# A change to a kernel

A Trainium2 kernel in raw Bass. Each change is traced through the code before it is run; then its result is given, and at the end why.

## The inputs

The reference program's inputs, by name, type and shape:

~~~text
x: float32 [2, 256, 128]
ctx_1024: float32 [2, 512, 128]
L0_xattn_sa_ln_g: float32 [128]
L0_xattn_sa_ln_b: float32 [128]
L0_xattn_sa_in_w: float32 [384, 128]
L0_xattn_sa_in_b: float32 [384]
L0_xattn_sa_out_w: float32 [128, 128]
L0_xattn_sa_out_b: float32 [128]
L0_xattn_ca_q_ln_g: float32 [128]
L0_xattn_ca_q_ln_b: float32 [128]
L0_xattn_ca_kv_ln_g: float32 [128]
L0_xattn_ca_kv_ln_b: float32 [128]
L0_xattn_ca_in_w: float32 [384, 128]
L0_xattn_ca_in_b: float32 [384]
L0_xattn_ca_out_w: float32 [128, 128]
L0_xattn_ca_out_b: float32 [128]
L0_xattn_moe_ln_g: float32 [128]
L0_xattn_moe_ln_b: float32 [128]
L0_xattn_router_w: float32 [8, 128]
L0_xattn_router_b: float32 [8]
L0_xattn_e_fc1_w: float32 [8, 512, 128]
L0_xattn_e_fc1_b: float32 [8, 512]
L0_xattn_e_fc2_w: float32 [8, 128, 512]
L0_xattn_e_fc2_b: float32 [8, 128]
~~~

## The kernel

This version passes the check below. Parts that the changes do not touch are left out, as marked.

~~~python
from contextlib import ExitStack
import numpy as np
import concourse.bass as bass
from concourse import mybir
F32 = mybir.dt.float32
F32R = mybir.dt.float32r
BF16 = mybir.dt.bfloat16
ALU = mybir.AluOpType
ACT = mybir.ActivationFunctionType
AXX = mybir.AxisListType.X
D, H, E, DFF, B = 128, 16, 8, 512, 2
DH = D // H
L, S = 256, 512
EPS = 1e-5
SCALE = DH ** -0.5
NC1 = DFF // D
QT = L // 128
NP_TILES = 16
SLOTS = 9
ONES_PAIR = float(np.array([0x3F803F80], np.uint32).view(np.float32)[0])
MAXROW = SLOTS * DH
(SA_G, SA_B, CQ_G, CQ_B, CKV_G, CKV_B, MOE_G, MOE_B, SA_BQ, SA_BK, CA_BQ, CA_BK, FC1_B) = range(13)
NCOLS = FC1_B + E * NC1
SQ, SK, SV, SO, CQ, CK, CV, CO = range(8)
SA_BV, SA_BO, CA_BV, CA_BO = range(4)
PASS1 = (0, 16, 32, 48, 80, 96, 112, 128)
PASS2 = (26, 44, 60, 76, 104, 120, 136, 152)
M_LAG = 2
V_LAG = 3
CTX = ((2, 10, 12, 16, 20), (52, 56, 60, 64, 68))
OUT = (21, 23, 25, 28, 29, 31)
OUT_LATE = (21, 23, 25, 27, 27, 29, 31, 31, 33, 35)
OUT_LAST = (19, 20, 21, 22, 22, 23, 24, 24, 25, 26)
DVE_LAG = {"qk": 0, "ck": 1, "cv": 1, "cq": 1, "oT": 1, "op": 1, "rt": 1, "wT": 1}
S1_BANKS, S2_BANKS = 2, 3
N_STEPS = PASS2[7] + 19
def nbk(u):
    return 1 if u < 4 else 2
BASE = [0, 8, 16, 24, 32, 48, 64, 80, 96]
AFTER = {t: [] for t in range(-1, N_STEPS + 17)}
AFTER[-1] = [("xT", 0), ("qk", 0), ("xT", 1), ("qk", 1), ("v", 0), ("v", 1)]
for _u in range(8):
    AFTER[PASS1[_u] + 15 + M_LAG].append(("m", _u))
for _b in range(B):
    for _t, _x in zip(CTX[_b], ("cs", "cn", "cT", "ck", "cv")):
        AFTER[_t].append((_x, _b))
for _u in range(8):
    for _t, _x in (zip(OUT, ("oT", "aT", "op", "yn", "yT", "cq")) if _u < 4 else
                   zip(OUT_LATE if _u < 7 else OUT_LAST, ("oT", "aT", "op", "wn", "wT", "rt", "ex", "rg", "gT", "b2"))):
        AFTER[PASS2[_u] + _t].append((_x, _u))
for _n in range(E * B):
    AFTER[N_STEPS + _n].append(("e", _n))
AFTER_DVE = {t: [x for s in AFTER for x in AFTER[s] if s + (DVE_LAG.get(x[0], 0) if 0 <= s < N_STEPS - 4 else 0) == t]
             for t in AFTER}
MISC = {x: n for n, x in enumerate(
    x for t in AFTER for x in AFTER[t] if x[0] not in ("cs", "cn", "yn", "wn", "ex", "rg", "e"))}
SPLITS = [x for x in MISC if x[0] in ("qk", "ck", "cq")]
PARTS = [sum(2 if x[0] == "qk" else 1 for x in SPLITS[:j]) for j in range(len(SPLITS) + 1)]
NORMS = [("x", 0), ("x", 1)] + [
    {"cs": ("c", x[1]), "op": ("y" if x[1] < 4 else "w", x[1] % 4)}[x[0]]
    for t in AFTER for x in AFTER[t] if x[0] in ("cs", "op")]
NORM_TILES = {"x": QT, "c": S // 128, "y": 1, "w": 1}
def pass1_at(t):
    return next(((u, t - PASS1[u]) for u in range(8) if 0 <= t - PASS1[u] < H), None)
def pass2_at(t):
    return next(((u, t - PASS2[u]) for u in range(8) if 0 <= t - PASS2[u] < H), None)
def av_at(t):
    return next(((u, g) for u in range(8) for g in range(4) if t == PASS2[u] + 4 * g + 3 + V_LAG), None)
def xattn_moe(nc, x, ctx_in, attn_w, cols, rows, rb, w1, w2, rw, b2, ident, tri, out):
    with ExitStack() as stack:
        def sb(name, shape, dt=F32):
            return stack.enter_context(nc.sbuf_tensor(name, shape, dt))
        def ps(name, shape, dt=F32):
            return stack.enter_context(nc.psum_tensor(name, shape, dt))
        def sem(name):
            return stack.enter_context(nc.semaphore(name))
        x_sb = sb("x_sb", [128, B * QT, D])
        c_sb = sb("c_sb", [128, B * 4, D])
        aw = sb("aw", [128, 8, D])
        col = sb("col", [128, NCOLS])
# ... lines 81 to 95 left out
        mhalf = sb("mhalf", [128, 4])
        z_lat = sb("z_lat", [128, B * QT, D])
        zx = zy = z_lat
        zc = c_sb
        xT = sb("xT", [128, B, L])
        cT = sb("cT", [128, B, S])
        yT = wT = xT
        wT_hi = sb("wT_hi", [128, B, L], F32R)
        wT_lo = sb("wT_lo", [128, B, L], F32R)
        v_self = sb("v_self", [128, B, 2, H, DH + 1])
        v_cross = sb("v_cross", [128, B, 4, H, DH + 1])
        part_q = sb("part_q", [128, 2 * B, 3, 128], BF16)
        part_k = sb("part_k", [128, B, 3, S], BF16)
        part_ks, part_kc = part_k[:, :, :, 0:L], part_k
        rest = sb("rest", [128, 512])
        q_op = sb("q_op", [128, 4, H, 128], BF16)
        k_self = sb("k_self", [128, B, H, L], BF16)
        k_cross = sb("k_cross", [128, B, H, S], BF16)
        negmax = sb("negmax", [128, 2, H])
        negmax_parts = sb("negmax_parts", [128, 2, 2, H], BF16)
        negmaxT = sb("negmaxT", [2 * H, 2, 128], BF16)
        probs = sb("probs", [128, NP_TILES, 512])
        av_sb = sb("av_sb", [128, 4, 128])
# ... lines 119 to 131 left out
        ex = sb("ex", [128, E])
# ... lines 133 to 138 left out
        s2 = ps("s2", [128, S2_BANKS, 512])
        avp = ps("avp", [128, 512])
        misc = ps("misc", [128, 2, 512])
        score_banks = [s1[:, k, :] for k in range(S1_BANKS)] + [s2[:, k, :] for k in range(S2_BANKS)]
        fc1_ring, fc2_ring = score_banks[0:4], [avp[:, :], score_banks[4]]
        scr_q = nc.dram_tensor("scr_q", [8, 3, D, 128], BF16, kind="Internal").ap()
        scr_ks = nc.dram_tensor("scr_ks", [B, 3, D, L], BF16, kind="Internal").ap()
        scr_kc = nc.dram_tensor("scr_kc", [B, 3, D, S], BF16, kind="Internal").ap()
# ... lines 147 to 149 left out
        ld_w1 = [sem(f"ld_w1_{e}") for e in range(E)]
        ld_w2, ld_rw, ld_b2 = sem("ld_w2"), sem("ld_rw"), sem("ld_b2")
        w1_hi_ready, w1_ready, wT_ready = sem("w1_hi_ready"), sem("w1_ready"), sem("wT_ready")
        ld_id, ld_tri = sem("ld_id"), sem("ld_tri")
        idb_ready, mhalf_ready, v_ones, av_zero = sem("idb_ready"), sem("mhalf_ready"), sem("v_ones"), sem("av_zero")
        q_wiped = [sem(f"q_wiped{u}") for u in range(4)]
        k_wiped = [sem(f"k_wiped{k}") for k in range(4)]
        var_ready, rstd_ready = sem("var_ready"), sem("rstd_ready")
        z_ready = {n: sem(f"z{n[0]}{n[1]}") for n in NORMS}
        misc_full = [sem(f"misc_full{k}") for k in range(2)]
        misc_read = [sem(f"misc_read{k}") for k in range(2)]
        hi_ready, parts_ready = sem("hi_ready"), sem("parts_ready")
        q_stored = [sem(f"q_stored{k}") for k in range(len(SPLITS))]
        k_stored = [sem(f"k_stored{k}") for k in range(len(SPLITS))]
        q_ready = [sem(f"q_ready{u}") for u in range(8)]
        k_ready = [sem(f"k_ready{k}") for k in range(4)]
        s1_full, s1_read = sem("s1_full"), sem("s1_read")
        negmax_ready = sem("negmax_ready")
        max_rows = [sem(f"max_rows{u}") for u in range(8)]
        s2_full, probs_ready = sem("s2_full"), sem("probs_ready")
        av_full, av_read = sem("av_full"), sem("av_read")
        res_ready, res2_ready = sem("res_ready"), sem("res2_ready")
        shifted_ready, ex_ready, gates_ready = sem("shifted_ready"), sem("ex_ready"), sem("gates_ready")
        fc1_full, gelu_ready, fc2_full, acc_step = sem("fc1_full"), sem("gelu_ready"), sem("fc2_full"), sem("acc_step")
        stored = sem("stored")
        dve_own = sem("dve_own")
        def bank(item):
            return MISC[item] % 2
        def wait_full(eng, item):
            eng.wait_ge(misc_full[bank(item)], MISC[item] // 2 + 1)
        def wait_free(eng, item):
            if MISC[item] // 2 > 0:
                eng.wait_ge(misc_read[bank(item)], MISC[item] // 2)
        def wait_read(eng, item):
            eng.wait_ge(misc_read[bank(item)], MISC[item] // 2 + 1)
        def parts_of(item):
            kind, idx = item
            tiles = lambda m: m[:, 0:L].rearrange("p (t c) -> p t c", c=128)
            if kind == "qk":
                return [(lambda m: m[:, L:2 * L], lambda t: part_ks[:, idx, t, :], SA_BK),
                        (tiles, lambda t: part_q[:, QT * idx:QT * (idx + 1), t, :], SA_BQ)]
            if kind == "ck":
                return [(lambda m: m[:, 0:S], lambda t: part_kc[:, idx, t, :], CA_BK)]
            return [(lambda m: m[:, 0:128], lambda t: part_q[:, idx, t, :], CA_BQ)]
        block = stack.enter_context(nc.Block())
        @block.sync
        def _(sp):
            tok = x.rearrange("(t p) d -> p t d", p=128)
            ctok = ctx_in.rearrange("(t p) d -> p t d", p=128)
            for b in range(B):
                sp.dma_start(x_sb[:, QT * b:QT * (b + 1), :], tok[:, QT * b:QT * (b + 1), :]).then_inc(ld_x[b], 16)
                if b == 0:
                    sp.dma_start(idf[:, :], ident).then_inc(ld_id, 16)
                    sp.dma_start(col[:, :], cols).then_inc(ld_col, 16)
                    sp.dma_start(aw[:, 0:4, :], attn_w[:, 0:4, :]).then_inc(ld_aw, 16)
            sp.dma_start(c_sb[:, 0:4, :], ctok[:, 0:4, :]).then_inc(ld_c[0], 16)
            sp.dma_start(row[:, :, :], rows.unsqueeze(0).broadcast_to([128, 4, D])).then_inc(ld_row, 16)
            sp.dma_start(aw[:, 4:8, :], attn_w[:, 4:8, :]).then_inc(ld_aw2, 16)
            experts_asked = 0
            for j, item in enumerate(SPLITS):
                kind, idx = item
                units = [QT * idx, QT * idx + 1] if kind == "qk" else [4 + idx] if kind == "cq" else []
                keys = {"qk": (scr_ks, part_ks, k_self, 0), "ck": (scr_kc, part_kc, k_cross, 2)}.get(kind)
                if keys:
                    scr, part, op, base = keys
                    sp.wait_ge(parts_ready, PARTS[j] + 1)
                    sp.dma_start(scr[idx].rearrange("t p c -> p t c"), part[:, idx]).then_inc(k_stored[j], 16)
                if units:
                    first = units[0]
                    sp.wait_ge(parts_ready, PARTS[j + 1])
                    sp.dma_start(scr_q[first:first + len(units)].rearrange("u t p c -> p u t c"),
                                 part_q[:, first % 4:first % 4 + len(units)]).then_inc(q_stored[j], 16)
                if keys:
                    sp.wait_ge(k_stored[j], 16)
                    sp.wait_ge(k_wiped[base + idx], 1)
                    for t in range(3):
                        src = scr[idx, t].rearrange("(d h) c -> d (h c)", d=DH)
                        sp.dma_start(op[3 * DH * t:3 * DH * (t + 1), idx],
                                     src.unsqueeze(0).broadcast_to([3, DH, src.shape[-1]])
                                     ).then_inc(k_ready[base + idx], 16)
                for u in units:
                    sp.wait_ge(q_stored[j], 16)
                    sp.wait_ge(q_wiped[u % 4], 1)
                    src = scr_q[u].rearrange("t (d h) c -> (t d) (h c)", d=DH)
                    sp.dma_start(q_op[0:MAXROW, u % 4], src.unsqueeze(0).broadcast_to([3, 3 * DH, H * 128])
                                 ).then_inc(q_ready[u], 16)
                if kind == "ck" and idx == 0:
                    sp.dma_start(c_sb[:, 4:8, :], ctok[:, 4:8, :]).then_inc(ld_c[1], 16)
                    sp.dma_start(rb_bc[:, :], rb.unsqueeze(0).broadcast_to([128, E])).then_inc(ld_rb, 16)
                    sp.dma_start(tri_sb[:, :, :], tri).then_inc(ld_tri, 16)
                    sp.dma_start(rw_sb[:, :], rw).then_inc(ld_rw, 16)
                    sp.dma_start(b2_sb[:, :], b2).then_inc(ld_b2, 16)
                if kind == "cq":
                    for e in range(2 * idx, 2 * idx + 2):
                        if e >= 2:
                            sp.wait_ge(w1_ready, e - 1)
                        sp.dma_start(w1_sb[:, e % 2], w1[:, e]).then_inc(ld_w1[e], 16)
                        sp.dma_start(w2_sb[:, e], w2[:, e]).then_inc(ld_w2, 16)
            out_t = out.rearrange("(t p) d -> p t d", p=128)
            for b in range(B):
                sp.wait_ge(acc_step, E * (b + 1))
                sp.dma_start(out_t[:, QT * b:QT * (b + 1), :], acc[:, QT * b:QT * (b + 1), :]).then_inc(stored, 16)
            sp.wait_ge(stored, 16 * B)
        @block.gpsimd
        def _(pool):
            def power(n):
                w = NORM_TILES[NORMS[n][0]]
                pool.wait_ge(var_ready, n + 1)
                nc.gpsimd.tensor_tensor(rstd[:, n, 0:w], veps[:, n, 0:w], mhalf[:, 0:w], ALU.pow).then_inc(rstd_ready, 1)
            def cut_w1(e):
                pool.wait_ge(ld_w1[e], 16)
                nc.gpsimd.tensor_scalar(w1_hi[:, e], w1_sb[:, e % 2], 1.0, 1.0, ALU.mult, ALU.mult).then_inc(w1_hi_ready, 1)
                pool.wait_ge(w1_hi_ready, e + 1)
                nc.gpsimd.tensor_tensor(w1_lo[:, e], w1_sb[:, e % 2], w1_hi[:, e].bitcast(F32), ALU.subtract).then_inc(w1_ready, 1)
            def wipe_q(u):
                nc.gpsimd.memset(q_op[:, u].bitcast(F32), 0.0).then_inc(q_wiped[u], 1)
            def wipe_k(blk):
                k = k_self[:, blk] if blk < 2 else k_cross[:, blk - 2]
                nc.gpsimd.memset(k.bitcast(F32), ONES_PAIR).then_inc(k_wiped[blk], 1)
            nc.gpsimd.memset(mhalf[:, :], -0.5).then_inc(mhalf_ready, 1)
            wipe_k(0)
            pool.wait_ge(mhalf_ready, 1)
            power(0)
            power(1)
            wipe_q(1)
            nc.gpsimd.memset(v_self[:], 1.0).then_inc(v_ones, 1)
            wipe_k(1)
            wipe_q(2)
            wipe_q(3)
            nc.gpsimd.memset(v_cross[:], 1.0).then_inc(v_ones, 1)
            wipe_k(2)
            pool.wait_ge(ld_row, 16)
            for b in range(B):
                pool.wait_ge(ld_x[b], 16)
            for t in range(B * QT):
                last = nc.gpsimd.tensor_tensor(res[:, t, :], x_sb[:, t, :], row[:, SA_BO, :], ALU.add)
            last.then_inc(res_ready, 1)
            power(2)
            wipe_k(3)
            for n in range(3, len(NORMS)):
                name, idx = NORMS[n]
                power(n)
                if name == "y":
                    wait_read(pool, ("op", idx))
                    nc.gpsimd.tensor_tensor(res2[:, idx, :], x1[:, idx, :], row[:, CA_BO, :], ALU.add).then_inc(res2_ready, 1)
                    if idx:
                        cut_w1(2 * idx - 2)
                        cut_w1(2 * idx - 1)
                    if idx == 3:
                        cut_w1(6)
                        cut_w1(7)
        @block.scalar
        def _(act):
            def identity(dst, src, bias, scale=1.0):
                return nc.scalar.activation(dst, src, ACT.Identity, bias=bias, scale=scale)
            def c(j):
                return col[:, j:j + 1]
            def extra(item):
                kind, idx = item[0], item[1]
                if kind == "ex":
                    act.wait_ge(shifted_ready, idx - 3)
                    nc.scalar.activation(ex[:, :], shifted[:, :], ACT.Exp).then_inc(ex_ready, 1)
                elif kind == "e":
                    gelus(idx)
                if kind in ("cs", "cn", "yn", "wn", "rt", "ex", "rg", "v", "cv", "op", "oT", "b2", "e"):
                    return
                wait_full(act, item)
                m = misc[:, bank(item), :]
                free = misc_read[bank(item)]
                if kind == "xT":
                    identity(xT[:, idx, :], m[:, 0:L], c(SA_B), c(SA_G)).then_inc(free, 1)
                elif kind == "cT":
                    identity(cT[:, idx, :], m[:, 0:S], c(CKV_B), c(CKV_G)).then_inc(free, 1)
                elif kind == "yT":
                    identity(yT[:, idx // 2, 128 * (idx % 2):128 * (idx % 2 + 1)], m[:, 0:128], c(CQ_B), c(CQ_G)).then_inc(free, 1)
                elif kind == "wT":
                    b, at = idx // 2 - 2, 128 * (idx % 2)
                    identity(wT_hi[:, b, at:at + 128], m[:, 0:128], c(MOE_B), c(MOE_G))
                    identity(wT[:, b, at:at + 128], m[:, 0:128], c(MOE_B), c(MOE_G)).then_inc(free, 1)
                elif kind in ("qk", "ck", "cq"):
                    if kind == "ck":
                        act.wait_ge(k_stored[SPLITS.index(("qk", idx))], 16)
                    elif kind == "cq":
                        act.wait_ge(q_stored[SPLITS.index(("qk", idx // 2))], 16)
                    for view, part, bias in parts_of(item):
                        last = identity(part(0), view(m), c(bias))
                    last.then_inc(hi_ready, 1)
                elif kind == "aT":
                    nc.scalar.copy(attnT[:, :], m[:, 0:128]).then_inc(free, 1)
                elif kind == "gT":
                    nc.scalar.copy(gatesT[:, idx - 4, :], m[0:E, 0:128]).then_inc(free, 1)
                elif kind == "m":
                    u = idx
                    if u >= 2:
                        act.wait_ge(max_rows[u - 2], 16)
                    nc.scalar.copy(negmaxT[:, u % 2, :], m.bitcast(BF16)[0:2 * H, 0:128]).then_inc(free, 1)
                    wait_read(act, item)
                    act.dma_start(q_op[MAXROW:MAXROW + 2, u % 4, :, :], negmaxT[:, u % 2, :]).then_inc(max_rows[u], 16)
            def gelus(n):
                e = n % E
                for cp in range(2):
                    act.wait_ge(fc1_full, 2 * n + cp + 1)
                    if n >= 3 and cp == 0:
                        act.wait_ge(fc2_full, n - 2)
                    for q in range(2):
                        k = 2 * cp + q
                        last = nc.scalar.activation(
                            probs[:, 2 * (n % 3) + cp, L * q:L * (q + 1)], fc1_ring[(2 * n + cp) % 4][:, L * q:L * (q + 1)],
                            ACT.Gelu, bias=c(FC1_B + e * NC1 + k))
                    last.then_inc(gelu_ready, 1)
            act.wait_ge(mhalf_ready, 1)
            nc.scalar.activation(warm[:, :], mhalf[:, 0:1], ACT.Exp)
            act.wait_ge(ld_col, 16)
            for item in AFTER[-1]:
                extra(item)
            for t in range(N_STEPS + B * E):
                if pass2_at(t):
                    u, h = pass2_at(t)
                    if nbk(u) == 2 or h % 2:
                        n = BASE[u] + h * nbk(u) // 2
                        act.wait_ge(s2_full, n + 1)
                        if n >= NP_TILES:
                            old = n - NP_TILES
                            ou = max(q for q in range(8) if BASE[q] <= old)
                            act.wait_ge(av_full, 4 * ou + (old - BASE[ou]) // (2 * nbk(ou)) + 1)
                        nc.scalar.activation(probs[:, n % NP_TILES, :], s2[:, n % S2_BANKS, :], ACT.Exp,
                                             scale=SCALE).then_inc(probs_ready, 1)
                if av_at(t) and av_at(t)[1] == 3:
                    u = av_at(t)[0]
                    act.wait_ge(av_full, 4 * (u + 1))
                    if u:
                        wait_full(act, ("oT", u - 1))
                    nc.scalar.copy(av_sb[:, :, :], avp[:, :].rearrange("p (g c) -> p g c", c=128)).then_inc(av_read, 1)
                for item in AFTER[t]:
                    extra(item)
        @block.vector
        def _(dve):
            own = [0]
            def link(ins):
                own[0] += 1
                ins.then_inc(dve_own, 1)
                dve.wait_ge(dve_own, own[0])
            def norm_stats(name, src):
                n, w = NORMS.index(name), NORM_TILES[name[0]]
                for t in range(w):
                    last = nc.vector.bn_stats(stats[:, t, :], src[:, t, :])
                link(last)
                for t in range(w):
                    last = nc.vector.bn_aggr(mv[:, n, t, :], stats[:, t, :])
                link(last)
                nc.vector.tensor_scalar_add(veps[:, n, 0:w], mv[:, n, 0:w, 1], EPS).then_inc(var_ready, 1)
            def norm(name, src, z):
                n, w = NORMS.index(name), NORM_TILES[name[0]]
                dve.wait_ge(rstd_ready, n + 1)
                for t in range(w):
                    last = nc.vector.tensor_scalar(z[:, t, :], src[:, t, :], mv[:, n, t, 0:1], rstd[:, n, t:t + 1],
                                                   ALU.subtract, ALU.mult)
                last.then_inc(z_ready[name], 1)
            def negmax_split(u):
                dve.wait_ge(s1_read, BASE[u + 1])
                if u >= 2:
                    wait_full(dve, ("m", u - 2))
                link(nc.vector.tensor_copy(negmax_parts[:, u % 2, 0, :], negmax[:, u % 2]))
                nc.vector.tensor_tensor(negmax_parts[:, u % 2, 1, :], negmax[:, u % 2],
                                        negmax_parts[:, u % 2, 0, :], ALU.subtract).then_inc(negmax_ready, 1)
            def split(item):
                j = SPLITS.index(item)
                m = misc[:, bank(item), :]
                wait_full(dve, item)
                dve.wait_ge(hi_ready, j + 1)
                for view, part, bias in parts_of(item):
                    last = nc.vector.scalar_tensor_tensor(view(rest), view(m), col[:, bias:bias + 1], part(0),
                                                          ALU.add, ALU.subtract)
                last.then_inc(misc_read[bank(item)], 1)
                wait_read(dve, item)
                for view, part, bias in parts_of(item):
                    link(nc.vector.tensor_copy(part(1), view(rest)))
                    last = nc.vector.tensor_tensor(part(2), view(rest), part(1), ALU.subtract)
                    last.then_inc(parts_ready, 1)
                dve.wait_ge(parts_ready, PARTS[j + 1])
            def values(item, v, bias):
                w = 2 if item[0] == "v" else 4
                wait_full(dve, item)
                for t in range(w):
                    last = nc.vector.tensor_tensor(
                        v[:, t, :, 0:DH], misc[:, bank(item), D * t:D * (t + 1)].rearrange("p (h d) -> p h d", d=DH),
                        row[:, bias, :].rearrange("p (h d) -> p h d", d=DH), ALU.add)
                last.then_inc(misc_read[bank(item)], 1)
            def rank_logits(item):
                wait_full(dve, item)
                nc.vector.tensor_tensor(lg[:, :], misc[:, bank(item), 0:E], rb_bc[:, :], ALU.add).then_inc(misc_read[bank(item)], 1)
                wait_read(dve, item)
                link(nc.vector.tensor_reduce(top[:, :], lg[:, :], AXX, ALU.max))
                nc.vector.tensor_scalar(shifted[:, :], lg[:, :], top[:, 0:1], None, ALU.subtract).then_inc(shifted_ready, 1)
                mine = lg[:, :].unsqueeze(2).broadcast_to([128, E, E])
                others = lg[:, :].unsqueeze(1).broadcast_to([128, E, E])
# ... lines 446 to 450 left out
            def set_gates(u):
                dve.wait_ge(ex_ready, u - 3)
                link(nc.vector.scalar_tensor_tensor(rank[:, :], rank[:, :], 1.5, ex[:, :], ALU.is_lt, ALU.mult))
                link(nc.vector.tensor_reduce(den[:, :], rank[:, :], AXX, ALU.add))
                link(nc.vector.reciprocal(den[:, :], den[:, :]))
                nc.vector.tensor_scalar(gates[:, u - 4, :], rank[:, :], den[:, 0:1], None, ALU.mult).then_inc(gates_ready, 1)
                dve.wait_ge(gates_ready, u - 3)
            def add_expert(n):
                b, e = divmod(n, E)
                dve.wait_ge(fc2_full, n + 1)
                for q in range(QT):
                    t = QT * b + q
                    last = nc.vector.scalar_tensor_tensor(acc[:, t, :], fc2_ring[n % 2][:, D * q:D * (q + 1)],
                                                          gates[:, t, e:e + 1], acc[:, t, :], ALU.mult, ALU.add)
                last.then_inc(acc_step, 1)
                dve.wait_ge(acc_step, n + 1)
            def extra(item):
                kind, idx = item[0], item[1]
                if kind == "cs":
                    dve.wait_ge(ld_c[idx], 16)
                    norm_stats(("c", idx), c_sb[:, 4 * idx:4 * idx + 4, :])
                elif kind == "cn":
                    norm(("c", idx), c_sb[:, 4 * idx:4 * idx + 4, :], zc[:, 4 * idx:4 * idx + 4, :])
                elif kind in ("qk", "ck", "cq"):
                    split(item)
                elif kind == "v":
                    dve.wait_ge(ld_row, 16)
                    dve.wait_ge(v_ones, 1)
                    values(item, v_self[:, idx], SA_BV)
                elif kind == "cv":
                    dve.wait_ge(v_ones, 2)
                    values(item, v_cross[:, idx], CA_BV)
                elif kind == "oT":
                    wait_full(dve, item)
                    o = misc[:, bank(item), :].rearrange("p (h c) -> p h c", c=32)
                    link(nc.vector.reciprocal(rsum[:, :], o[:, :, DH]))
                    if idx:
                        wait_full(dve, ("aT", idx - 1))
                    nc.vector.tensor_tensor(attn[:, :].rearrange("p (h d) -> p h d", d=DH), o[:, :, 0:DH],
                                            rsum[:, :].unsqueeze(2).broadcast_to([128, H, DH]),
                                            ALU.mult).then_inc(misc_read[bank(item)], 1)
                    wait_read(dve, item)
                elif kind == "op":
# ... lines 494 to 499 left out
                    nc.vector.tensor_tensor(x1[:, t, :], misc[:, bank(item), 0:128], res[:, t, :],
                                            ALU.add).then_inc(misc_read[bank(item)], 1)
                    wait_read(dve, item)
                    norm_stats(("y" if idx < 4 else "w", t), x1[:, t:t + 1, :])
# ... lines 504 to 508 left out
                elif kind == "wT":
                    wait_read(dve, item)
                    b, at = idx // 2 - 2, 128 * (idx % 2)
                    nc.vector.tensor_tensor(wT_lo[:, b, at:at + 128], wT[:, b, at:at + 128],
                                            wT_hi[:, b, at:at + 128].bitcast(F32), ALU.subtract).then_inc(wT_ready, 1)
                elif kind == "rt":
                    if idx == 4:
                        dve.wait_ge(ld_rb, 16)
                        dve.wait_ge(ld_tri, 16)
                    rank_logits(item)
                elif kind == "rg":
                    set_gates(idx)
                elif kind == "b2":
                    wait_full(dve, item)
                    t = idx - 4
                    nc.vector.tensor_tensor(acc[:, t, :], misc[:, bank(item), 0:D], x2[:, t, :],
                                            ALU.add).then_inc(misc_read[bank(item)], 1)
                    wait_read(dve, item)
                elif kind == "e" and idx:
                    add_expert(idx - 1)
            nc.vector.memset(avp[:, :], 0.0).then_inc(av_zero, 1)
            nc.vector.memset(q_op[:, 0], 0.0).then_inc(q_wiped[0], 1)
            for b in range(B):
                dve.wait_ge(ld_x[b], 16)
                norm_stats(("x", b), x_sb[:, QT * b:QT * (b + 1), :])
                if b == 0:
                    dve.wait_ge(ld_id, 16)
                    nc.vector.tensor_copy(idb[:, :], idf[:, :]).then_inc(idb_ready, 1)
                    norm(("x", b), x_sb[:, QT * b:QT * (b + 1), :], zx[:, QT * b:QT * (b + 1), :])
            norm(("x", 1), x_sb[:, QT:2 * QT, :], zx[:, QT:2 * QT, :])
            dve.wait_ge(ld_col, 16)
            for item in AFTER[-1]:
                extra(item)
            for t in range(N_STEPS + B * E):
# ... lines 543 to 560 left out
        def _(pe):
            def mm(dst, lhsT, rhs, start=True, stop=True):
                return nc.tensor.matmul(dst, lhsT, rhs, start=start, stop=stop)
            def extra(item):
# ... lines 565 to 567 left out
                if kind == "e":
                    fc1(idx)
                    if idx:
                        fc2(idx - 1)
                    return
                m = misc[:, bank(item), :]
                wait_free(pe, item)
                if kind in ("xT", "cT", "yT", "wT"):
                    name = (kind[0], idx % 4 if kind == "wT" else idx)
                    z = zc if kind == "cT" else z_lat
                    w = NORM_TILES[kind[0]]
                    pe.wait_ge(z_ready[name], 1)
                    for t in range(w):
                        last = nc.tensor.transpose(m[:, 128 * t:128 * (t + 1)], z[:, w * name[1] + t, :], idf[:, :])
                elif kind == "qk":
                    wait_read(pe, ("xT", idx))
                    mm(m[:, L:2 * L], aw[:, SK, :], xT[:, idx, :])
                    last = mm(m[:, 0:L], aw[:, SQ, :], xT[:, idx, :])
                elif kind == "v":
                    for t in range(2):
                        last = mm(m[:, D * t:D * (t + 1)], xT[:, idx, 128 * t:128 * (t + 1)], aw[:, SV, :])
                elif kind == "ck":
                    pe.wait_ge(ld_aw2, 16)
                    wait_read(pe, ("cT", idx))
                    last = mm(m, aw[:, CK, :], cT[:, idx, :])
                elif kind == "cv":
                    for t in range(4):
                        last = mm(m[:, D * t:D * (t + 1)], cT[:, idx, 128 * t:128 * (t + 1)], aw[:, CV, :])
                elif kind == "cq":
                    wait_read(pe, ("yT", idx))
                    last = mm(m[:, 0:128], aw[:, CQ, :], yT[:, idx // 2, 128 * (idx % 2):128 * (idx % 2 + 1)])
                elif kind == "m":
# ... lines 600 to 607 left out
                elif kind == "aT":
                    wait_read(pe, ("oT", idx))
                    last = nc.tensor.transpose(m[:, 0:128], attn[:, :], idf[:, :])
                elif kind == "op":
                    wait_read(pe, ("aT", idx))
                    last = mm(m[:, 0:D], attnT[:, :], aw[:, SO if idx < 4 else CO, :])
                elif kind == "rt":
                    pe.wait_ge(ld_rw, 16)
                    wait_read(pe, ("wT", idx))
                    last = mm(m[:, 0:E], wT[:, idx // 2 - 2, 128 * (idx % 2):128 * (idx % 2 + 1)], rw_sb[:, :])
                elif kind == "gT":
                    pe.wait_ge(gates_ready, idx - 3)
                    last = nc.tensor.transpose(m[0:E, 0:128], gates[:, idx - 4, :], idf[:, :])
                elif kind == "b2":
                    pe.wait_ge(ld_b2, 16)
                    wait_read(pe, ("gT", idx))
                    last = mm(m[:, 0:D], gatesT[:, idx - 4, :], b2_sb[:, :])
                last.then_inc(misc_full[bank(item)], 1)
            def keys(u):
                return k_self[:, u // 2] if u < 4 else k_cross[:, u // 2 - 2]
            def pass1(u, h):
                k = keys(u)
                if h == 0:
                    pe.wait_ge(q_ready[u], 16)
                    pe.wait_ge(k_ready[u // 2], 16 * 3)
                n, at = BASE[u] + h * nbk(u) // 2, (L * (h % 2) if nbk(u) == 1 else 0)
                if n >= S1_BANKS and at == 0:
                    pe.wait_ge(s1_read, n - S1_BANKS + 1)
                last = mm(s1[:, n % S1_BANKS, at:at + k.shape[-1]], q_op[:, u % 4, h, :], k[:, h, :])
                if h % 2 or nbk(u) == 2:
                    last.then_inc(s1_full, 1)
            def pass2(u, h):
                k, chunks = keys(u), 2 * nbk(u)
                if h == 0:
                    pe.wait_ge(max_rows[u], 16)
                n = BASE[u] + h * nbk(u) // 2
                if n >= S2_BANKS and (h % 2 == 0 or nbk(u) == 2):
                    pe.wait_ge(probs_ready, n - S2_BANKS + 1)
                for kc in range(chunks):
                    at = 128 * ((h * chunks + kc) % 4)
                    last = mm(s2[:, n % S2_BANKS, at:at + 128], k[:, h, 128 * kc:128 * (kc + 1)], q_op[:, u % 4, h, :])
                if h % 2 or nbk(u) == 2:
                    last.then_inc(s2_full, 1)
            def times_v(u, g):
                b, chunks = (u // 2) % 2, 2 * nbk(u)
                v = v_self[:, b] if u < 4 else v_cross[:, b]
                if g == 0:
                    wait_read(pe, ("v" if u < 4 else "cv", b))
                    if u:
                        pe.wait_ge(av_read, u)
# ... lines 658 to 666 left out
            def fc1(n):
# ... lines 668 to 674 left out
                if e == 0:
                    pe.wait_ge(wT_ready, QT * (b + 1))
                for cp in range(2):
                    f = 2 * n + cp
# ... lines 679 to 686 left out
            def fc2(n):
                b, e = divmod(n, E)
                pe.wait_ge(gelu_ready, 2 * n + 2)
                if n >= 2:
                    pe.wait_ge(acc_step, n - 1)
                for q in range(QT):
                    for k in range(NC1):
                        hidden = probs[:, 2 * (n % 3) + k // 2, L * (k % 2) + 128 * q:L * (k % 2) + 128 * (q + 1)]
                        last = mm(fc2_ring[n % 2][:, D * q:D * (q + 1)], hidden, w2_sb[:, e, k, :],
                                  start=k == 0, stop=k == NC1 - 1)
                last.then_inc(fc2_full, 1)
            pe.wait_ge(ld_id, 16)
            pe.wait_ge(ld_aw, 16)
            pe.wait_ge(av_zero, 1)
            for item in AFTER[-1]:
                extra(item)
            for t in range(N_STEPS + B * E):
                if pass1_at(t):
                    pass1(*pass1_at(t))
                if pass2_at(t):
                    pass2(*pass2_at(t))
# ... lines 708 to 712 left out
def kernel(**inputs):
# ... lines 714 to 717 left out
    def qkvo(in_w, out_w):
        wq, wk, wv = in_w[0:D], in_w[D:2 * D], in_w[2 * D:]
        return [wq[order].T, wk[order].T, wv.T, out_w.T]
# ... lines 721 to 743 left out
    for name, v in host.items():
        v = np.ascontiguousarray(v)
        arrays[name + "_dram"] = v
        args.append(nc.dram_tensor(name + "_dram", v.shape, mybir.dt.from_np(v.dtype), kind="ExternalInput").ap())
    out = nc.dram_tensor("out_dram", [B * L, D], F32, kind="ExternalOutput").ap()
# ... lines 749 to 752 left out
~~~

## The check

Each version is built for the chip and then run in the instruction-level simulator with its race detector on. The run must end, and the outputs must be finite and agree with the reference within bounds. A version can fail by a data race, a semaphore race, a deadlock, NaN or inf, wrong values, a read of memory that it has not written, or a refusal by the build. The simulator fills memory that was never written with NaN and refuses most reads of bytes that still belong to an earlier tile. The race detector takes semaphore waits and drains, with what follows from them, as order. Queue order serves between TensorE's matmuls and transposes, except in the row-tile case below; on another engine it does not order a compute instruction's write after an earlier compute instruction's read, whatever the distance. It also counts as data races, when nothing orders them, two engines on one PSUM bank and 32-partition quadrant, reads included; two matmuls from different row tiles of one tiling mode into one bank and quadrant; and two Pool instructions in which different Q7 cores both read or both write the same 16 partitions, the cores being counted from each operand's start partition. A wait on an engine's compute instruction covers its earlier compute instructions. Most reads of SBUF or PSUM bytes last written under another tensor's name are refused, padding included.

## Change 1, to the kernel above

~~~diff
--- before.py
+++ after.py
@@ -17,6 +17,7 @@
 QT = L // 128
 NP_TILES = 16
 SLOTS = 9
+WARM = 11
 ONES_PAIR = float(np.array([0x3F803F80], np.uint32).view(np.float32)[0])
 MAXROW = SLOTS * DH
 (SA_G, SA_B, CQ_G, CQ_B, CKV_G, CKV_B, MOE_G, MOE_B, SA_BQ, SA_BK, CA_BQ, CA_BK, FC1_B) = range(13)
@@ -28,25 +29,32 @@
 M_LAG = 2
 V_LAG = 3
 CTX = ((2, 10, 12, 16, 20), (52, 56, 60, 64, 68))
-OUT = (21, 23, 25, 28, 29, 31)
-OUT_LATE = (21, 23, 25, 27, 27, 29, 31, 31, 33, 35)
-OUT_LAST = (19, 20, 21, 22, 22, 23, 24, 24, 25, 26)
-DVE_LAG = {"qk": 0, "ck": 1, "cv": 1, "cq": 1, "oT": 1, "op": 1, "rt": 1, "wT": 1}
+OUT = (
+    (21, 23, 25, 28, 29, 31),
+    (21, 23, 25, 28, 29, 31),
+    (21, 23, 25, 28, 29, 31),
+    (21, 23, 25, 28, 29, 31),
+    (21, 23, 25, 27, 27, 29, 31, 31, 33, 35),
+    (21, 23, 25, 27, 27, 29, 31, 31, 33, 35),
+    (21, 23, 25, 27, 27, 29, 31, 31, 33, 35),
+    (19, 20, 21, 22, 22, 23, 24, 24, 25, 26),
+)
+DVE_LAG = {"ck": 1, "cv": 1, "cq": 1, "oT": 1, "op": 1, "rt": 1, "wT": 1}
 S1_BANKS, S2_BANKS = 2, 3
-N_STEPS = PASS2[7] + 19
+N_STEPS = PASS2[7] + 16 + V_LAG
 def nbk(u):
     return 1 if u < 4 else 2
 BASE = [0, 8, 16, 24, 32, 48, 64, 80, 96]
 AFTER = {t: [] for t in range(-1, N_STEPS + 17)}
-AFTER[-1] = [("xT", 0), ("qk", 0), ("xT", 1), ("qk", 1), ("v", 0), ("v", 1)]
+AFTER[-1] = [("xT", 0), ("sk", 0), ("sq", 0), ("xT", 1), ("sk", 1), ("sq", 1), ("v", 0), ("v", 1)]
 for _u in range(8):
     AFTER[PASS1[_u] + 15 + M_LAG].append(("m", _u))
 for _b in range(B):
     for _t, _x in zip(CTX[_b], ("cs", "cn", "cT", "ck", "cv")):
         AFTER[_t].append((_x, _b))
 for _u in range(8):
-    for _t, _x in (zip(OUT, ("oT", "aT", "op", "yn", "yT", "cq")) if _u < 4 else
-                   zip(OUT_LATE if _u < 7 else OUT_LAST, ("oT", "aT", "op", "wn", "wT", "rt", "ex", "rg", "gT", "b2"))):
+    for _t, _x in zip(OUT[_u], ("oT", "aT", "op", "yn", "yT", "cq") if _u < 4 else
+                      ("oT", "aT", "op", "wn", "wT", "rt", "ex", "rg", "gT", "b2")):
         AFTER[PASS2[_u] + _t].append((_x, _u))
 for _n in range(E * B):
     AFTER[N_STEPS + _n].append(("e", _n))
@@ -54,8 +62,7 @@
              for t in AFTER}
 MISC = {x: n for n, x in enumerate(
     x for t in AFTER for x in AFTER[t] if x[0] not in ("cs", "cn", "yn", "wn", "ex", "rg", "e"))}
-SPLITS = [x for x in MISC if x[0] in ("qk", "ck", "cq")]
-PARTS = [sum(2 if x[0] == "qk" else 1 for x in SPLITS[:j]) for j in range(len(SPLITS) + 1)]
+SPLITS = [x for x in MISC if x[0] in ("sk", "sq", "ck", "cq")]
 NORMS = [("x", 0), ("x", 1)] + [
     {"cs": ("c", x[1]), "op": ("y" if x[1] < 4 else "w", x[1] % 4)}[x[0]]
     for t in AFTER for x in AFTER[t] if x[0] in ("cs", "op")]
@@ -106,7 +113,6 @@
         v_cross = sb("v_cross", [128, B, 4, H, DH + 1])
         part_q = sb("part_q", [128, 2 * B, 3, 128], BF16)
         part_k = sb("part_k", [128, B, 3, S], BF16)
-        part_ks, part_kc = part_k[:, :, :, 0:L], part_k
         rest = sb("rest", [128, 512])
         q_op = sb("q_op", [128, 4, H, 128], BF16)
         k_self = sb("k_self", [128, B, H, L], BF16)
@@ -159,8 +165,7 @@
         misc_full = [sem(f"misc_full{k}") for k in range(2)]
         misc_read = [sem(f"misc_read{k}") for k in range(2)]
         hi_ready, parts_ready = sem("hi_ready"), sem("parts_ready")
-        q_stored = [sem(f"q_stored{k}") for k in range(len(SPLITS))]
-        k_stored = [sem(f"k_stored{k}") for k in range(len(SPLITS))]
+        parts_stored = [sem(f"parts_stored{k}") for k in range(len(SPLITS))]
         q_ready = [sem(f"q_ready{u}") for u in range(8)]
         k_ready = [sem(f"k_ready{k}") for k in range(4)]
         s1_full, s1_read = sem("s1_full"), sem("s1_read")
@@ -184,13 +189,14 @@
             eng.wait_ge(misc_read[bank(item)], MISC[item] // 2 + 1)
         def parts_of(item):
             kind, idx = item
-            tiles = lambda m: m[:, 0:L].rearrange("p (t c) -> p t c", c=128)
-            if kind == "qk":
-                return [(lambda m: m[:, L:2 * L], lambda t: part_ks[:, idx, t, :], SA_BK),
-                        (tiles, lambda t: part_q[:, QT * idx:QT * (idx + 1), t, :], SA_BQ)]
+            if kind == "sk":
+                return lambda m: m[:, 0:L], lambda t: part_k[:, idx, t, 0:L], SA_BK
+            if kind == "sq":
+                return (lambda m: m[:, 0:L].rearrange("p (t c) -> p t c", c=128),
+                        lambda t: part_q[:, QT * idx:QT * (idx + 1), t, :], SA_BQ)
             if kind == "ck":
-                return [(lambda m: m[:, 0:S], lambda t: part_kc[:, idx, t, :], CA_BK)]
-            return [(lambda m: m[:, 0:128], lambda t: part_q[:, idx, t, :], CA_BQ)]
+                return lambda m: m[:, 0:S], lambda t: part_k[:, idx, t, :], CA_BK
+            return lambda m: m[:, 0:128], lambda t: part_q[:, idx, t, :], CA_BQ
         block = stack.enter_context(nc.Block())
         @block.sync
         def _(sp):
@@ -208,31 +214,27 @@
             experts_asked = 0
             for j, item in enumerate(SPLITS):
                 kind, idx = item
-                units = [QT * idx, QT * idx + 1] if kind == "qk" else [4 + idx] if kind == "cq" else []
-                keys = {"qk": (scr_ks, part_ks, k_self, 0), "ck": (scr_kc, part_kc, k_cross, 2)}.get(kind)
-                if keys:
-                    scr, part, op, base = keys
-                    sp.wait_ge(parts_ready, PARTS[j] + 1)
-                    sp.dma_start(scr[idx].rearrange("t p c -> p t c"), part[:, idx]).then_inc(k_stored[j], 16)
-                if units:
-                    first = units[0]
-                    sp.wait_ge(parts_ready, PARTS[j + 1])
-                    sp.dma_start(scr_q[first:first + len(units)].rearrange("u t p c -> p u t c"),
-                                 part_q[:, first % 4:first % 4 + len(units)]).then_inc(q_stored[j], 16)
-                if keys:
-                    sp.wait_ge(k_stored[j], 16)
-                    sp.wait_ge(k_wiped[base + idx], 1)
+                sp.wait_ge(parts_ready, j + 1)
+                if kind in ("sk", "ck"):
+                    scr, op, blk = (scr_ks, k_self, idx) if kind == "sk" else (scr_kc, k_cross, 2 + idx)
+                    sp.dma_start(scr[idx].rearrange("t p c -> p t c"), part_k[:, idx, :, 0:scr.shape[-1]]
+                                 ).then_inc(parts_stored[j], 16)
+                    sp.wait_ge(parts_stored[j], 16)
+                    sp.wait_ge(k_wiped[blk], 1)
                     for t in range(3):
                         src = scr[idx, t].rearrange("(d h) c -> d (h c)", d=DH)
                         sp.dma_start(op[3 * DH * t:3 * DH * (t + 1), idx],
-                                     src.unsqueeze(0).broadcast_to([3, DH, src.shape[-1]])
-                                     ).then_inc(k_ready[base + idx], 16)
-                for u in units:
-                    sp.wait_ge(q_stored[j], 16)
-                    sp.wait_ge(q_wiped[u % 4], 1)
-                    src = scr_q[u].rearrange("t (d h) c -> (t d) (h c)", d=DH)
-                    sp.dma_start(q_op[0:MAXROW, u % 4], src.unsqueeze(0).broadcast_to([3, 3 * DH, H * 128])
-                                 ).then_inc(q_ready[u], 16)
+                                     src.unsqueeze(0).broadcast_to([3, DH, src.shape[-1]])).then_inc(k_ready[blk], 16)
+                else:
+                    first, n = (QT * idx, QT) if kind == "sq" else (4 + idx, 1)
+                    sp.dma_start(scr_q[first:first + n].rearrange("u t p c -> p u t c"),
+                                 part_q[:, first % 4:first % 4 + n]).then_inc(parts_stored[j], 16)
+                    sp.wait_ge(parts_stored[j], 16)
+                    for u in range(first, first + n):
+                        sp.wait_ge(q_wiped[u % 4], 1)
+                        src = scr_q[u].rearrange("t (d h) c -> (t d) (h c)", d=DH)
+                        sp.dma_start(q_op[0:MAXROW, u % 4], src.unsqueeze(0).broadcast_to([3, 3 * DH, H * 128])
+                                     ).then_inc(q_ready[u], 16)
                 if kind == "ck" and idx == 0:
                     sp.dma_start(c_sb[:, 4:8, :], ctok[:, 4:8, :]).then_inc(ld_c[1], 16)
                     sp.dma_start(rb_bc[:, :], rb.unsqueeze(0).broadcast_to([128, E])).then_inc(ld_rb, 16)
@@ -326,14 +328,13 @@
                     b, at = idx // 2 - 2, 128 * (idx % 2)
                     identity(wT_hi[:, b, at:at + 128], m[:, 0:128], c(MOE_B), c(MOE_G))
                     identity(wT[:, b, at:at + 128], m[:, 0:128], c(MOE_B), c(MOE_G)).then_inc(free, 1)
-                elif kind in ("qk", "ck", "cq"):
+                elif kind in ("sk", "sq", "ck", "cq"):
                     if kind == "ck":
-                        act.wait_ge(k_stored[SPLITS.index(("qk", idx))], 16)
+                        act.wait_ge(parts_stored[SPLITS.index(("sk", idx))], 16)
                     elif kind == "cq":
-                        act.wait_ge(q_stored[SPLITS.index(("qk", idx // 2))], 16)
-                    for view, part, bias in parts_of(item):
-                        last = identity(part(0), view(m), c(bias))
-                    last.then_inc(hi_ready, 1)
+                        act.wait_ge(parts_stored[SPLITS.index(("sq", idx // 2))], 16)
+                    view, part, bias = parts_of(item)
+                    identity(part(0), view(m), c(bias)).then_inc(hi_ready, 1)
                 elif kind == "aT":
                     nc.scalar.copy(attnT[:, :], m[:, 0:128]).then_inc(free, 1)
                 elif kind == "gT":
@@ -417,16 +418,13 @@
                 m = misc[:, bank(item), :]
                 wait_full(dve, item)
                 dve.wait_ge(hi_ready, j + 1)
-                for view, part, bias in parts_of(item):
-                    last = nc.vector.scalar_tensor_tensor(view(rest), view(m), col[:, bias:bias + 1], part(0),
-                                                          ALU.add, ALU.subtract)
-                last.then_inc(misc_read[bank(item)], 1)
+                view, part, bias = parts_of(item)
+                nc.vector.scalar_tensor_tensor(view(rest), view(m), col[:, bias:bias + 1], part(0),
+                                               ALU.add, ALU.subtract).then_inc(misc_read[bank(item)], 1)
                 wait_read(dve, item)
-                for view, part, bias in parts_of(item):
-                    link(nc.vector.tensor_copy(part(1), view(rest)))
-                    last = nc.vector.tensor_tensor(part(2), view(rest), part(1), ALU.subtract)
-                    last.then_inc(parts_ready, 1)
-                dve.wait_ge(parts_ready, PARTS[j + 1])
+                link(nc.vector.tensor_copy(part(1), view(rest)))
+                nc.vector.tensor_tensor(part(2), view(rest), part(1), ALU.subtract).then_inc(parts_ready, 1)
+                dve.wait_ge(parts_ready, j + 1)
             def values(item, v, bias):
                 w = 2 if item[0] == "v" else 4
                 wait_full(dve, item)
@@ -471,7 +469,7 @@
                     norm_stats(("c", idx), c_sb[:, 4 * idx:4 * idx + 4, :])
                 elif kind == "cn":
                     norm(("c", idx), c_sb[:, 4 * idx:4 * idx + 4, :], zc[:, 4 * idx:4 * idx + 4, :])
-                elif kind in ("qk", "ck", "cq"):
+                elif kind in ("sk", "sq", "ck", "cq"):
                     split(item)
                 elif kind == "v":
                     dve.wait_ge(ld_row, 16)
@@ -526,8 +524,8 @@
                     wait_read(dve, item)
                 elif kind == "e" and idx:
                     add_expert(idx - 1)
+            nc.vector.memset(q_op[:, 0].bitcast(F32), 0.0).then_inc(q_wiped[0], 1)
             nc.vector.memset(avp[:, :], 0.0).then_inc(av_zero, 1)
-            nc.vector.memset(q_op[:, 0], 0.0).then_inc(q_wiped[0], 1)
             for b in range(B):
                 dve.wait_ge(ld_x[b], 16)
                 norm_stats(("x", b), x_sb[:, QT * b:QT * (b + 1), :])
@@ -579,10 +577,9 @@
                     pe.wait_ge(z_ready[name], 1)
                     for t in range(w):
                         last = nc.tensor.transpose(m[:, 128 * t:128 * (t + 1)], z[:, w * name[1] + t, :], idf[:, :])
-                elif kind == "qk":
+                elif kind in ("sk", "sq"):
                     wait_read(pe, ("xT", idx))
-                    mm(m[:, L:2 * L], aw[:, SK, :], xT[:, idx, :])
-                    last = mm(m[:, 0:L], aw[:, SQ, :], xT[:, idx, :])
+                    last = mm(m[:, 0:L], aw[:, SK if kind == "sk" else SQ, :], xT[:, idx, :])
                 elif kind == "v":
                     for t in range(2):
                         last = mm(m[:, D * t:D * (t + 1)], xT[:, idx, 128 * t:128 * (t + 1)], aw[:, SV, :])
@@ -695,6 +692,9 @@
                         last = mm(fc2_ring[n % 2][:, D * q:D * (q + 1)], hidden, w2_sb[:, e, k, :],
                                   start=k == 0, stop=k == NC1 - 1)
                 last.then_inc(fc2_full, 1)
+            pe.wait_ge(q_wiped[0], 1)
+            for _ in range(WARM):
+                mm(s2[:, S2_BANKS - 1, :], q_op[:, 0, 0, :], q_op[:, 0, 4:8, :])
             pe.wait_ge(ld_id, 16)
             pe.wait_ge(ld_aw, 16)
             pe.wait_ge(av_zero, 1)
~~~

### Trace

1. Hunks in order.
 - Constants: `WARM = 11`.
 - `OUT` becomes one table per unit, `DVE_LAG` loses "qk", `N_STEPS` is rewritten, and `AFTER[-1]` holds "sk" and "sq" in place of "qk".
 - `PARTS` goes, and `SPLITS` grows.
 - `part_ks`/`part_kc` go. `q_stored`/`k_stored` become `parts_stored`.
 - `parts_of` returns one triple.
 - SP loop: one `parts_ready` wait per item, with key and query branches over `scr_ks`, `scr_kc`, `scr_q`, `k_self`, `k_cross`, `q_op`.
 - ACT: one identity per item. DVE `split`: one pass through `rest`.
 - DVE start: the `q_op[:, 0]` memset moves ahead of `avp` and is bitcast to F32.
 - PE: "sk"/"sq" each do one matmul. Eleven warm matmuls go into `s2[:, 2, :]` before the `ld_id` wait.

2. Tables. `N_STEPS` was 152+19 and is now 152+16+3, both 171. Each `OUT[_u]` row equals the old row that `_u` selected: u 0-3, u 4-6 and u 7. The item name lists have the same lengths, 6 and 10. A missing lag key reads as 0 through `DVE_LAG.get(x[0], 0)`, and the items in slot -1 have lag 0 anyway. The schedule after slot -1 is unaltered.

3. Bank numbering. `MISC` was xT0 0, qk0 1, xT1 2, qk1 3, v0 4, v1 5. It is now xT0 0, sk0 1, sq0 2, xT1 3, sk1 4, sq1 5, v0 6, v1 7. Every later item moves by 2, so it keeps its bank, and its counts rise by one; each bank gained exactly one use. The formulas in `wait_full`, `wait_free` and `wait_read` follow the index, so no literal count is stale.

4. Can the new prologue deadlock or overwrite a bank?
 - PE xT0 waits only for z x0.
 - sk0 (bank 1, first use) waits `misc_read[0]>=1`, which ACT gives after xT0.
 - sq0 (bank 0) needs `misc_read[0]>=1`, met.
 - xT1 (bank 1) needs `misc_read[1]>=1`, which DVE gives in split sk0 after `hi_ready>=1` from ACT.
 - sk1 (bank 0) needs `misc_read[0]>=2` from split sq0, and its `wait_read` on xT1 is `misc_read[1]>=2`.
 - sq1 needs `misc_read[1]>=2`. v0 needs `misc_read[0]>=3` from sk1, and v1 needs `misc_read[1]>=3` from sq1.
 
 ACT and DVE walk the same list in the same order, and DVE has already done both x norms. No item waits for a later one, so there is no cycle. The v matmuls read `xT` with no wait of their own, but PE already waited for it at sk0 and sk1.

5. Do ACT and DVE meet on one bank during a split? ACT's `identity(part(0), view(m), c(bias)).then_inc(hi_ready, 1)` finishes before DVE passes `dve.wait_ge(hi_ready, j + 1)`. PE reuses the bank only after DVE's `misc_read`, which therefore covers ACT's read too. The count j+1 fits one increment per split: ten items, ten increments.

6. `rest` is now rewritten from column 0 by every split. Does split sq0's write meet split sk0's reads? The write of `rest` is followed by `wait_read(dve, item)`, the copy is linked, and the last subtract carries `parts_ready`. Then `dve.wait_ge(parts_ready, j + 1)` holds the next split. That wait covers both reads, so the reuse is ordered.

7. Views for sq: `m[:, 0:L]` as [128, 2, 128], `part_q[:, 2*idx:2*idx+2, t, :]` as [128, 2, 128], and `rest` viewed the same way. The shapes agree. DVE's `scalar_tensor_tensor` has one PSUM tensor input (`m`) and one SBUF input (`part(0)`), within the PSUM limit the Trainium skill gives in "PSUM — Partial Sum Buffer": at most one tensor input from PSUM.

8. SP, first trips.
 - j=0 (sk0) waits `parts_ready>=1`, stores `part_k[:, 0, :, 0:256]` into `scr_ks[0]`, waits `parts_stored[0]>=16` and `k_wiped[0]`, then issues three loads, 48 on `k_ready[0]`.
 - j=1 (sq0) waits 2, stores units 0 and 1, waits its own semaphore, then loads `q_op` 0 and 1 after `q_wiped[0]` and `q_wiped[1]`.
 - A middle ck takes `scr_kc` with width 512 and `blk` 2+idx; a last cq takes `first` 7, `part_q[:, 3:4]`, `q_op` slot 3.
 
 PE waits `16 * 3` on `k_ready` and 16 on `q_ready`, which match. Each store has its own semaphore, so no wait mixes increments.

9. Waits that went with removed blocks. The old ACT waits before overwriting `part_k` and `part_q` were on `k_stored` and `q_stored` of qk. The new ones are `parts_stored[SPLITS.index(("sk", idx))]` for ck and `("sq", idx // 2)` for cq. `sk` filled `part_k[:, idx]`, and `sq` idx//2 filled `part_q` slots 2(idx//2) and the next, which include slot idx. DVE writes parts 1 and 2 only after `hi_ready`, hence after those waits. This closes.

10. The warm matmuls read `q_op[:, 0]`. Are those bytes written? `nc.vector.memset(q_op[:, 0].bitcast(F32), 0.0)` covers 16×128 bf16, 4096 bytes per partition, as 1024 fp32 words, and `pe.wait_ge(q_wiped[0], 1)` follows its completion. Plane 0 and planes 4:8 both lie inside it, under the same name. DVE waits for nothing before that memset, so PE cannot hang there.

11. Later writes to `q_op[:, 0]`: SP's load for u=0 comes after `parts_ready>=2`. DVE raises that after waiting `misc_full` for sq0, a PE matmul queued behind all eleven warm ones. The Trainium skill page "TensorE: Matmul & The Clock Gate" states that matmuls start and end in program order. The write after read is therefore ordered. ACT's rows 72 and 73 are written later still, after pass 1.

12. The warm output is [128, 512] fp32, exactly bank 2 of `s2`. The memset of `avp` running beside it touches another bank: s1 holds two, s2 three, `avp` one, `misc` two, eight in all. Pass 2 first writes `s2` bank 2 at n=2 from the same queue with full-array operands, and ACT reads it only after `s2_full`. With `start=True`, the old zeros are not added in.

13. Is the warm matmul's operand form legal? lhsT is [128, 128] bf16, and rhs is [128, 4, 128] bf16, contiguous, 512 columns. The output has the same 512 columns but two dimensions. The Trainium skill gives a moving maximum of 128×512 and does not say that the dimension counts must agree. Whether the builder compares shapes or element counts is not visible in the printed lines, so a small doubt stays open.

14. Swapping the two DVE memsets puts unrelated memories side by side. PE still waits `av_zero` before its first items. The semaphore count falls from 16 store semaphores to 10, and no SBUF is added. Parts of `extra` on PE and other bodies are left out; nothing printed refers to a removed name.

15. The forecast is a pass. The riskiest new access is the warm read of `q_op[:, 0]`, closed before by `pe.wait_ge(q_wiped[0], 1)` and after by SP's `sp.wait_ge(parts_ready, j + 1)`. The remaining risk is a build check on the three-dimensional rhs.

Verdict before the run: it passes the check (chance of passing: 90 in 100).

### Result

The version passed the check.

## Why change 1 passed

A near version failed with a data race:

~~~text
PsumBankConflict: PSUM bank conflict (core 0): DVE READ(misc) and the earlier Activation READ(misc) both use PSUM bank 7, partitions 0-31, and nothing orders them: the earlier instruction is Activation instruction #4 and engine DVE is only synchronized with Activation instructions through #3.
Prior Instruction I-249 : ACT Activation out=[dt.bfloat16@part_q_set:[[1536, 128], [384, 2], [1, 128]]] in=[dt.float32@misc_set+512:[[1024, 128], [1, 256]], dt.float32@col_set+8:[[44, 128], [1, 1]], 1, 0] func=ActivationFunctionType.Identity  update:S[hi_ready]++1
[cut]
~~~

From that version to this one (the hunks that bear on the fault; 8 others are left out):

~~~diff
--- before.py
+++ after.py
@@ -193,11 +190,12 @@
         def parts_of(item):
             kind, idx = item
-            tiles = lambda m: m[:, 0:L].rearrange("p (t c) -> p t c", c=128)
-            if kind == "qk":
-                return [(lambda m: m[:, L:2 * L], lambda t: part_ks[:, idx, t, :], SA_BK),
-                        (tiles, lambda t: part_q[:, QT * idx:QT * (idx + 1), t, :], SA_BQ)]
+            if kind == "sk":
+                return lambda m: m[:, 0:L], lambda t: part_k[:, idx, t, 0:L], SA_BK
+            if kind == "sq":
+                return (lambda m: m[:, 0:L].rearrange("p (t c) -> p t c", c=128),
+                        lambda t: part_q[:, QT * idx:QT * (idx + 1), t, :], SA_BQ)
             if kind == "ck":
-                return [(lambda m: m[:, 0:S], lambda t: part_kc[:, idx, t, :], CA_BK)]
-            return [(lambda m: m[:, 0:128], lambda t: part_q[:, idx, t, :], CA_BQ)]
+                return lambda m: m[:, 0:S], lambda t: part_k[:, idx, t, :], CA_BK
+            return lambda m: m[:, 0:128], lambda t: part_q[:, idx, t, :], CA_BQ
         block = stack.enter_context(nc.Block())
         @block.sync
@@ -335,11 +329,11 @@
                     identity(wT_hi[:, b, at:at + 128], m[:, 0:128], c(MOE_B), c(MOE_G))
                     identity(wT[:, b, at:at + 128], m[:, 0:128], c(MOE_B), c(MOE_G)).then_inc(free, 1)
-                elif kind in ("qk", "ck", "cq"):
+                elif kind in ("sk", "sq", "ck", "cq"):
                     if kind == "ck":
-                        act.wait_ge(k_stored[SPLITS.index(("qk", idx))], 16)
+                        act.wait_ge(parts_stored[SPLITS.index(("sk", idx))], 16)
                     elif kind == "cq":
-                        act.wait_ge(q_stored[SPLITS.index(("qk", idx // 2))], 16)
-                    for view, part, bias in parts_of(item):
-                        identity(part(0), view(m), c(bias)).then_inc(hi_ready, 1)
+                        act.wait_ge(parts_stored[SPLITS.index(("sq", idx // 2))], 16)
+                    view, part, bias = parts_of(item)
+                    identity(part(0), view(m), c(bias)).then_inc(hi_ready, 1)
                 elif kind == "aT":
                     nc.scalar.copy(attnT[:, :], m[:, 0:128]).then_inc(free, 1)
@@ -424,17 +418,12 @@
                 m = misc[:, bank(item), :]
                 wait_full(dve, item)
-                results = parts_of(item)
-                for k, (view, part, bias) in enumerate(results):
-                    dve.wait_ge(hi_ready, PARTS[j] + k + 1)
-                    cut = nc.vector.scalar_tensor_tensor(view(rest), view(m), col[:, bias:bias + 1], part(0),
-                                                         ALU.add, ALU.subtract)
-                    if k < len(results) - 1:
-                        link(cut)
-                    else:
-                        cut.then_inc(misc_read[bank(item)], 1)
-                        wait_read(dve, item)
-                    link(nc.vector.tensor_copy(part(1), view(rest)))
-                    nc.vector.tensor_tensor(part(2), view(rest), part(1), ALU.subtract).then_inc(parts_ready, 1)
-                dve.wait_ge(parts_ready, PARTS[j + 1])
+                dve.wait_ge(hi_ready, j + 1)
+                view, part, bias = parts_of(item)
+                nc.vector.scalar_tensor_tensor(view(rest), view(m), col[:, bias:bias + 1], part(0),
+                                               ALU.add, ALU.subtract).then_inc(misc_read[bank(item)], 1)
+                wait_read(dve, item)
+                link(nc.vector.tensor_copy(part(1), view(rest)))
+                nc.vector.tensor_tensor(part(2), view(rest), part(1), ALU.subtract).then_inc(parts_ready, 1)
+                dve.wait_ge(parts_ready, j + 1)
             def values(item, v, bias):
                 w = 2 if item[0] == "v" else 4
~~~

The easiest place to break was a split: ACT and DVE both read one `misc` bank. The Trainium skill's PSUM page says two engines on one bank and quadrant collide, reads against reads included; the checker applies the same rule.

In this version every item has one triple. ACT issues one `identity(part(0), view(m), c(bias)).then_inc(hi_ready, 1)`, and DVE passes `dve.wait_ge(hi_ready, j + 1)` before its only read of `m`. PE refills the bank only after DVE's `misc_read`.

The near version kept "qk", with two results in one bank, and raised `hi_ready` per result. DVE's first cut waited only for `PARTS[j] + k + 1`, so it could read the bank while ACT's second Identity still read it. The message names that Identity: output `part_q_set`, input `misc_set+512` (bank index 1 of `misc`), Activation #4. By the printed code #1 is `warm`, #2 xT 0 and #3 the key part, and DVE was synchronized only through #3. The message does not print the DVE side, but by the printed code it is the key cut with k=0: the only DVE read of that bank that waits for the first `hi_ready` alone.

The kernel before the change also had two results per "qk", but `last.then_inc(hi_ready, 1)` came after both ACT reads, so DVE's one wait covered them.

On a chip. No chip run of this version is shown, and a pass in the simulator leaves that open.

The trace in hindsight. The forecast was right. Step 5 decided it: it asked whether ACT and DVE meet on one bank and closed with the `hi_ready` wait, the very order the near version lost. Recounted: ten splits, 16 store semaphores down to 10, 4096 bytes per partition wiped, bank parities in step 3 and the `misc_read` counts in step 4 all hold. The pass settles step 13's doubt: the builder accepted the three-dimensional rhs with a two-dimensional output. Step 12's count of two banks for `s1` rests on a left-out declaration, though `S1_BANKS` and bank 7 for `misc` fit it.

To carry over. When a hand-off between ACT and DVE over one PSUM bank is split into finer signals, check that the reader's first wait covers every access the other engine still makes to that bank, reads of other columns included.
